# A change to a kernel

A Trainium2 kernel in raw Bass. Each change is traced through the code before it is run; then its result is given, and at the end why.

## The inputs

The reference program's inputs, by name, type and shape:

~~~text
L0_attn_x: float32 [8, 256, 256]
L0_attn_Wq: float32 [256, 2048]
L0_attn_Wk: float32 [256, 512]
L0_attn_Wv: float32 [256, 512]
L0_attn_Wo: float32 [2048, 256]
L0_attn_gq: float32 [128]
L0_attn_gk: float32 [128]
L0_ffn_gate_w: float32 [8, 256]
L0_ffn_w1: float32 [8, 176, 256]
L0_ffn_w2: float32 [8, 256, 176]
L0_ffn_w3: float32 [8, 176, 256]
L0_ffn_sw1: float32 [176, 256]
L0_ffn_sw2: float32 [256, 176]
L0_ffn_sw3: float32 [176, 256]
L0_ffn_expert_bias: float32 [8]
L0_c: float32 [8, 256]
L0_wmod: float32 [256, 1536]
L1_attn_w_q: float32 [128, 256]
L1_attn_w_k: float32 [128, 256]
L1_attn_w_v: float32 [128, 256]
L1_attn_w_o: float32 [256, 128]
L1_attn_gate: float32 [1]
L1_attn_M: float32 [128, 128]
L1_attn_z: float32 [128]
L1_ffn_norm_w: float32 [256]
L1_ffn_gate_w: float32 [16, 256]
L1_ffn_gate_b: float32 [16]
L1_ffn_w1: float32 [16, 512, 256]
L1_ffn_b1: float32 [16, 512]
L1_ffn_w2: float32 [16, 256, 256]
L1_ffn_b2: float32 [16, 256]
L1_c: float32 [8, 256]
L1_wmod: float32 [256, 1536]
~~~

## The kernel

This version passes the check below. Parts that the changes do not touch are left out, as marked.

~~~python
import numpy as np
import concourse.bass as bass
from concourse import mybir
from contextlib import ExitStack
ALU = mybir.AluOpType
ACT = mybir.ActivationFunctionType
AXX = mybir.AxisListType.X
F32 = mybir.dt.float32
BF16 = mybir.dt.bfloat16
U32 = mybir.dt.uint32
I32 = mybir.dt.int32
NB, NT, NU = 8, 16, 128
EXPERTS, TOPK = (8, 16), (2, 4)
NBLK, REG, ROW = 79, 2048 + 128, 529
# ... lines 15 to 17 left out
SIGNAL = {
    stage: name
    for name, stages in {
# ... lines 21 to 25 left out
        "dense_on_pe": "d_mm d_t d_y", "dense_on_act": "d_tanh d_at", "dense_on_dve": "d_act",
        "gain_on_pool": "f_gain f_x",
        "set_on_act": "silu_t gate_t", "set_on_dve": "b1_one gate zrow ones_v", "set_on_pool": "zeros zrow_0",
        "count_on_pe": "n_mm n_pre n_sel", "count_on_dve": "n_blk n_tab n_bi",
        "block_on_pe": "x_t h_mm y_mm", "block_on_act": "w_in x_out e_tanh", "block_on_dve": "e_a e_b e_g e_act y_out",
        "b2_on_pe": "g_t g_mm", "b2_on_dve": "g_add",
        "lin_on_pe": "qk_mm vv_mm ls_mm num o1_t wo1", "lin_on_dve": "el_min el_out ls_mask den o1", "lin_on_act": "el_exp vv_out o1_out",
        "res_on_dve": "res",
    }.items()
    for stage in stages.split()
}
ENGINE = {
    stage: (engine, float(weight))
# ... lines 39 to 54 stand in the diff
        self.eng, self.passed = eng, {}
    def wait_ge(self, sem, value):
        if self.passed.get(sem.name, 0) < value:
            self.passed[sem.name] = value
            self.eng.wait_ge(sem, value)
class Chain:
    def __init__(self, sem):
        self.sem, self.n = sem, 0
    def up(self):
        self.n += 1
        return 1
class Plan:
# ... lines 67 to 71 left out
    def add(self, stage, *key, slot=0, by=1, bank=None, first=False, last=False):
        k = (stage, *key)
        sem = SIGNAL.get(stage, stage), slot
        n = self.count[sem] = self.count.get(sem, 0) + by
# ... lines 76 to 83 left out
    def chain(self, late, steps):
        self.chains.append([late, steps, next(steps), 0.0])
# ... lines 86 to 92 left out
        bank = ask.get("bank")
# ... lines 94 to 139 left out
def do(stage, *key, **how):
    return {"do": (stage, *key), **how}
def lay_out():
    p = Plan()
    KV, LATE, EARLY, UNIT, FILL = 0.0, 0.0, 0.1, 0.1, 1.0
# ... lines 145 to 150 left out
        bk = yield do("h_t", l, b, first=True, after=([("modc_out", 0)] + [("q_mm", 8 * b - 9)] * (b >= 2) if l == 0 else [("modc_out", 1)] + [("vv_mm", b - 1)] * (b > 0)))
        yield do("h_mod", l, b, bank=bk, last=True)
    def keys(b, t):
        bk = yield do("k_mm", b, t, first=True, after=[("h_mod", 0, b), ("in", "wk")])
# ... lines 155 to 158 left out
        bk = yield do("k_t", b, t, first=True, after=[("scores", 16 * (b - 1) - 1)] * (b >= 2))
        yield do("k_out", b, t, bank=bk, last=True)
    def values(b, t):
        bk = yield do("v_mm", b, t, first=True, after=[("h_mod", 0, b), ("in", "wv")] + [("pv", 16 * (b - 1) - 1)] * (b >= 2))
# ... lines 163 to 172 left out
        bk = yield do("modc_mm", 0, first=True, after=[("in", "wmA")])
# ... lines 174 to 243 left out
        bk = yield do("f_t", 0, b, first=True, after=[("s_mm", b - 1, 1), ("d_mm", b - 1, 1, 6), ("d_mm", b - 1, 1, 7)] * prev)
# ... lines 245 to 248 left out
        bk = yield do("f_gate", 0, b, first=True)
# ... lines 250 to 259 left out
        bk = yield do("s_mm", b, i, first=True, after=[("f_ht", 0, b), ("in", "sw")] + [("s_x", b - 1, i)] * (b > 0))
        yield do("s_tanh", b, i, bank=bk)
        yield do("s_act", b, i, bank=bk, last=True)
        bk = yield do("s_t", b, i, first=True)
        yield do("s_at", b, i, bank=bk, last=True)
        bk = yield do("d_y", b, i, first=True, after=[("d_at", b, i, 0), ("d_at", b, i, 1)])
# ... lines 266 to 271 left out
        before = [("d_act", b, 0, 6 + r)] if i else [("d_act", b - 1, 1, 6 + r)] * (b > 0)
# ... lines 273 to 279 left out
        bk = yield do("d_t", b, i, h, first=True, after=[("d_act", b, i, e) for e in range(4 * h, 4 * h + 4)] + was)
# ... lines 281 to 303 left out
    def ffn1(b):
# ... lines 305 to 312 left out
        yield do("f_src", b, after=[("f_send", 1, b - 1, 1, 3), ("f_t", 1, b - 1), ("g_t", b - 1)] * prev)
        yield do("f_gb", b, aside=True)
        bk = yield do("f_t", 1, b, first=True)
        yield do("f_ht", 1, b, bank=bk, last=True)
        bk = yield do("f_gate", 1, b, first=True)
        yield do("f_top", 1, b, bank=bk, last=True)
        yield do("f_exp", b, aside=True)
        yield do("f_hot", 1, b, after=[("f_rank", 1, b - 1)] * prev)
        yield do("f_sum", 1, b, after=[("f_exp", b)])
        bk = yield do("f_rank", 1, b, first=True, after=[("f_macc", 1, b - 1)] * prev, aside=True)
        yield do("f_macc", 1, b)
        if b in (PART - 1, NB - 1):
            p.chain(LATE, spread(b // (NB - 1)))
        yield do("f_w", 1, b)
        p.chain(LATE, offsets(b))
        yield do("f_pos", 1, b, bank=bk, last=True, after=[("f_rank", 1, b)])
        for i in range(2):
            for k in range(4):
                yield do("f_send", 1, b, i, k, slot=b % 4, by=16, aside=True, after=[("f_gb", b)])
    def offsets(b):
        bk = yield do("g_t", b, first=True)
        yield do("g_out", b, bank=bk, last=True, after=[("g_mm", b - 1)] * (b > 0))
        bk = yield do("g_mm", b, first=True)
        yield do("g_add", b, bank=bk, last=True)
        yield do("f_gain", b, after=[("f_send", 1, b, 1, 3)] * (b == NB - 1))
        if b + 2 < NB:
            yield do("bc", 1, b + 2, slot=4 + b % 2, by=16, aside=True, after=[("f_gb", b)])
        yield do("f_x", b)
        yield do("store", b, by=16)
    def spread(part):
# ... lines 343 to 357 stand in the diff
        after = [("n_bi", 0), ("res", 0, NB - 1), ("store", PART - 1), ("f_send", 1, PART - 1, 1, 3)] + [("y_out", n - RINGS[0])] * (n >= RINGS[0])
        yield do("xb", n, slot=n % RINGS[0], by=16, after=after)
        if n + 1 < FIRST:
            p.chain(FILL, block(n + 1))
        yield do("x_t", n, bank=1, first=True, late=0.0, after=[("x_out", n - 1)] * (n > 0))
        yield do("x_out", n, bank=1, last=True, late=0.0, after=[("h_mm", n - 2)] * (n >= 2))
        yield do("h_mm", n, bank=2 + n % 2, first=True, after=[("w_in", n)] + [("h_mm", n - 1)] * (n > 0))
        yield do("e_a", n, bank=2 + n % 2, after=[("e_act", n - 2)] * (n >= 2) + [("e_b", n - 1)] * (n > 0))
        p.chain(FILL, clamp(n))
        yield do("e_tanh", n, after=[("e_g", n - 2)] * (n >= 2))
        yield do("e_g", n)
# ... lines 369 to 424 left out
def build(nc, I, out):
    with ExitStack() as ctx:
# ... lines 427 to 434 left out
        own = {e: ctx.enter_context(nc.semaphore(f"{e}_own")) for e in ("dve", "act")}
        def done(stage, *key):
            slot, n = plan.value[(stage, *key)]
            return sems[slot], n
        def mine(stage, *key):
            return sems[plan.value[(stage, *key)][0]]
        bank = [ctx.enter_context(nc.psum_tensor(f"bank{i}", [128, 512], F32)) for i in range(8)]
        modD = [nc.dram_tensor(f"modD{l}", (8, 1536), F32, kind="Internal").ap() for l in range(2)]
        xsD = nc.dram_tensor("xsD", (128 + 16 * REG, ROW), F32, kind="Internal").ap()
        accD = nc.dram_tensor("accD", (2048, 256), F32, kind="Internal").ap()
        zD = nc.dram_tensor("zD", (128, ROW), F32, kind="Internal").ap()
# ... lines 446 to 450 left out
        RC = RB[:, 5504:12608]
# ... lines 452 to 456 left out
        wo1 = RC[:, 6848:7104]
# ... lines 458 to 509 left out
        identb, triadd, ustrict, ones_b = (cb16[:, 128 * i:128 * i + 128] for i in range(4))
# ... lines 511 to 514 left out
        baseE = sb("baseE", [128, 16])
# ... lines 516 to 537 left out
        Macc = sb("Macc", [128, NB + 1, 16], BF16)
# ... lines 539 to 548 left out
        to = sb("to", [128, 3], U32)
# ... lines 550 to 552 left out
        zi = sb("zi", [1, 16], I32)
        bi = sb("bi", [1, 2, 2, 80], I32)
        def route(l):
            E, K = EXPERTS[l], TOPK[l]
# ... lines 557 to 572 left out
        def psum(stage, *key):
            return bank[plan.at[(stage, *key)]]
# ... lines 575 to 597 left out
        def _(sp):
# ... lines 599 to 617 left out
            sp.dma_start(gw1[:, :, :].rearrange("p c n -> p (c n)"), I["gw1"]).then_inc(L["small1"], 16)
            sp.dma_start(gb1[:, :], I["L1_ffn_gate_b"].rearrange("(a n) -> a n", a=1).broadcast_to([128, 16])).then_inc(L["small1"], 16)
            sp.dma_start(nw[:, :], I["nw"]).then_inc(L["small1"], 16)
            sp.dma_start(b1[:, :, :].rearrange("p j e -> p (j e)"), I["b1"]).then_inc(L["bias"], 16)
            sp.dma_start(b2[:, :], I["L1_ffn_b2"]).then_inc(L["bias"], 16)
            sp.dma_start(Mz[:, 0:128], I["L1_attn_M"]).then_inc(L["small1"], 16)
            sp.dma_start(Mz[:, 128:129], I["L1_attn_z"].rearrange("(p a) -> p a", a=1)).then_inc(L["small1"], 16)
            sp.dma_start(gat[:, 0:1], I["L1_attn_gate"].rearrange("(a n) -> a n", a=1).broadcast_to([128, 1])).then_inc(L["small1"], 16)
            def mod_store(l):
                on.wait_ge(*done("mod_one", l))
                sp.dma_start(modD[l], mrow[:, :]).then_inc(mine("mod_store", l), 16)
            def bc(l, b):
                on.wait_ge(*done("mod_store", l))
                if l == 0 and b < 3:
                    on.wait_ge(*done("mod_mm", 0, 2))
# ... lines 633 to 635 left out
                elif l == 1 and b >= 2:
                    on.wait_ge(*done("f_gain", b - 2))
                    on.wait_ge(*done("f_gb", b - 2))
                    on.wait_ge(*done("f_add", 1, b - 2))
                else:
                    on.wait_ge(*done("modc_mm", 1))
                sp.dma_start(BC[:, (b % 4, 4 + b % 2)[l], :], modD[l][b:b + 1, 512:1536].broadcast_to([128, 1024])).then_inc(mine("bc", l, b), 16)
            def acc_zero():
                on.wait_ge(*done("zeros"))
                sp.dma_start(accD.rearrange("(a p) n -> p a n", p=128), zz.unsqueeze(1).broadcast_to([128, 16, 256])).then_inc(mine("acc_zero"), 16)
            def zrow_store():
# ... lines 647 to 657 stand in the diff
                    for sent in sent_first():
                        on.wait_ge(*sent)
                    on.wait_ge(*done("store", PART - 1))
                    on.wait_ge(*done("res", 0, NB - 1))
                    on.wait_ge(*done("wo", NU - 1))
                    if n >= RINGS[0]:
# ... lines 664 to 671 stand in the diff
                    if n >= FIRST + RINGS[1]:
                        on.wait_ge(*done("y_out", n - RINGS[1]))
                r = sp.value_load(table(1, n), min_val=0, max_val=16 * REG)
                sp.dma_start(rows(n)[:, 0:ROW], xsD[bass.ds(r, 128), :]).then_inc(mine("xb", n), 16)
            def w2x(n):
                on.wait_ge(*done("n_bi", n >= FIRST))
                on.wait_ge(*done("res", 0, NB - 1))
                on.wait_ge(*done("wo", NU - 1))
                if n >= 4:
                    on.wait_ge(*done("y_mm", n - 4))
                r = sp.value_load(table(0, n), min_val=0, max_val=15)
                sp.dma_start(W2[:, n % 4, :, :].rearrange("p c n -> p (c n)"), I["w2b"][bass.ds(r, 1), :, :].rearrange("a p n -> p (a n)")).then_inc(mine("w2x", n), 16)
            def w12():
                on.wait_ge(*done("wo", NU - 1))
                on.wait_ge(*done("res", 0, NB - 1))
                for q in range(4):
                    sp.dma_start(W1[:, 4 * q:4 * q + 4, :, :].rearrange("p e c n -> p (e c n)"), I["w1"][:, 4096 * q:4096 * q + 4096]).then_inc(mine("w12"), 16)
            def store(b):
# ... lines 690 to 696 stand in the diff
            on.wait_ge(*done("store", NB - 1))
            on.wait_ge(*done("merge"))
        @block.tensor
        def _(pe):
            on = Once(pe)
            def clear(*stage):
                held = plan.turn[stage]
                if held is not None:
                    on.wait_ge(*done(*held))
            def h_t(l, b):
                ps, x = psum("h_t", l, b), (xnA, xnL)[l]
                on.wait_ge(*done("ln_x", 2 * l, b))
# ... lines 709 to 713 left out
                m.then_inc(mine("h_t", l, b), 1)
            def k_mm(b, t):
                ps = psum("k_mm", b, t)
                on.wait_ge(*done("h_mod", 0, b))
# ... lines 718 to 721 left out
                m.then_inc(mine("k_mm", b, t), 1)
            def v_mm(b, t):
                ps = psum("v_mm", b, t)
                on.wait_ge(*done("h_mod", 0, b))
# ... lines 726 to 730 left out
            def k_t(b, t):
# ... lines 732 to 737 left out
            def mod_mm(l, n):
# ... lines 739 to 746 left out
            def modc_mm(l):
# ... lines 748 to 754 left out
            def f_t(l, b):
# ... lines 756 to 762 left out
            def f_gate(l, b):
                v, E = route(l), EXPERTS[l]
# ... lines 765 to 772 left out
            def f_rank(l, b):
# ... lines 774 to 786 left out
            def s_mm(b, i):
# ... lines 788 to 793 left out
            def s_t(b, i):
# ... lines 795 to 799 left out
            def d_mm(b, i, e):
# ... lines 801 to 807 left out
            def d_t(b, i, h):
# ... lines 809 to 817 left out
            def d_y(b, i):
# ... lines 819 to 864 left out
            def pv(u):
# ... lines 866 to 868 left out
                on.wait_ge(*done("v_out", b, 0))
                on.wait_ge(*done("v_out", b, 1))
                pe.matmul(psum("pv", u)[:, 0:256], v[:, 0, :], PT[:, u % 2, 0:256], start=True, stop=False, skip_group_check=True)
                pe.matmul(psum("pv", u)[:, 128:256], v[:, 1, :], PT[:, u % 2, 256:384], start=False, stop=True, skip_group_check=True).then_inc(mine("pv", u), 1)
            def wo(u):
# ... lines 874 to 876 left out
                if h == 0:
                    clear("wo", u)
                for t in range(2):
                    m = pe.matmul(bank[5][:, t * 256:t * 256 + 256], OT[:, u % 2, t * 128:t * 128 + 128], Wo[:, h, :], start=(h == 0 and t == 0), stop=(h == 15), skip_group_check=True)
                m.then_inc(mine("wo", u), 1)
            def n_mm(part):
                ps, Mt = psum("n_mm", part), Macc[:, (PART, NB)[part], :]
                on.wait_ge(*done("f_macc", 1, (PART, NB)[part] - 1))
                clear("n_mm", part)
                pe.matmul(ps[0:16, 0:1], Mt, ones_b[:, 0:1], start=True, stop=True)
                pe.matmul(ps[0:1, 16:32], ones_b[:, 0:1], Mt, start=True, stop=True).then_inc(mine("n_mm", part), 1)
            def n_pre(part):
                on.wait_ge(*done("n_blk", part))
                pe.matmul(psum("n_pre", part)[0:16, 40:41], ustrict[0:16, 0:16], spb[0:16, 0:1], start=True, stop=True).then_inc(mine("n_pre", part), 1)
            def n_sel(part):
                ps, w, E = psum("n_sel", part), nw_[part], 16
                on.wait_ge(*done("n_tab", part))
                pe.matmul(ps[0:1, 0:80], w[0:E, 3:4], w[0:E, 240:320], start=True, stop=True)
                pe.matmul(ps[0:1, 80:160], onesf[0:E, :], w[0:E, 240:320], start=True, stop=True)
                pe.matmul(ps[0:1, 160:240], ecol[0:E, 0:1], w[0:E, 240:320], start=True, stop=True).then_inc(mine("n_sel", part), 1)
            def x_t(n):
                on.wait_ge(*done("xb", n))
                clear("x_t", n)
                for c in range(2):
                    m = pe.transpose(psum("x_t", n)[:, c * 128:c * 128 + 128], rows(n)[:, c * 128:c * 128 + 128], ident[:, :])
                m.then_inc(mine("x_t", n), 1)
            def h_mm(n):
                ps = psum("h_mm", n)
                on.wait_ge(*done("w_in", n))
                on.wait_ge(*done("x_out", n))
# ... lines 907 to 910 left out
                m.then_inc(mine("h_mm", n), 1)
            def y_mm(n):
                ps = psum("y_mm", n)
                on.wait_ge(*done("e_act", n))
                on.wait_ge(*done("w2x", n))
# ... lines 916 to 918 left out
                m.then_inc(mine("y_mm", n), 1)
            def g_t(b):
# ... lines 921 to 926 left out
            def g_mm(b):
# ... lines 928 to 955 left out
            def num(b, t):
# ... lines 957 to 966 left out
                m.then_inc(mine("num", b, t), 1)
            def o1_t(b):
                on.wait_ge(*done("o1", b, 1))
                clear("o1_t", b)
                for t in range(2):
                    m = pe.transpose(psum("o1_t", b)[:, t * 128:t * 128 + 128], o1b[:, t, :], ident[:, :])
                m.then_inc(mine("o1_t", b), 1)
            def wo1_mm(b):
                on.wait_ge(*done("o1_out", b))
                clear("wo1", b)
                for t in range(2):
                    m = pe.matmul(psum("wo1", b)[:, t * 256:t * 256 + 256], O1T[:, t * 128:t * 128 + 128], wo1[:, :], start=True, stop=True)
                m.then_inc(mine("wo1", b), 1)
            run = {"h_t": h_t, "k_mm": k_mm, "v_mm": v_mm, "k_t": k_t, "mod_mm": mod_mm, "modc_mm": modc_mm, "f_t": f_t, "f_gate": f_gate, "f_rank": f_rank,
                   "s_mm": s_mm, "s_t": s_t, "d_mm": d_mm, "d_t": d_t, "d_y": d_y, "p_t": p_t, "scores": scores, "q_mm": q_mm, "q_ss": q_ss, "pv": pv, "wo": wo, "n_mm": n_mm,
                   "n_pre": n_pre, "n_sel": n_sel, "x_t": x_t, "h_mm": h_mm, "y_mm": y_mm, "g_t": g_t, "g_mm": g_mm, "qk_mm": qk_mm, "vv_mm": vv_mm, "ls_mm": ls_mm,
                   "num": num, "o1_t": o1_t, "wo1": wo1_mm}
            for stage, *key in plan.order:
                if stage in run:
                    run[stage](*key)
        @block.scalar
        def _(act):
            on = Once(act)
            act.dma_start(X[:, 0:2, :], x_v[:, 0:2, :]).then_inc(L["x0"], 16)
# ... lines 991 to 996 left out
            def tables():
# ... lines 998 to 1002 left out
                act.dma_start(ebias[:, :], I["L0_ffn_expert_bias"].rearrange("(a n) -> a n", a=1).broadcast_to([128, 8])).then_inc(L["tables"], 16)
            def h_mod(l, b):
                ps, dst = psum("h_mod", l, b), hT[:, b % 2, :, :] if l == 0 else h1
                on.wait_ge(*done("h_t", l, b))
                on.wait_ge(*done("modc_out", l))
# ... lines 1008 to 1013 left out
                m.then_inc(mine("h_mod", l, b), 1)
            def k_sq(b, t):
# ... lines 1016 to 1025 left out
            def v_out(b, t):
# ... lines 1027 to 1058 left out
            def f_sq(b):
# ... lines 1060 to 1064 left out
            def f_src(b):
# ... lines 1066 to 1074 left out
            def f_gb(b):
# ... lines 1076 to 1079 left out
            def f_ht(l, b):
# ... lines 1081 to 1092 left out
            def f_hb(l, b):
                if b:
                    on.wait_ge(*done("d_mm", b - 1, 1, 6))
                    on.wait_ge(*done("d_mm", b - 1, 1, 7))
                act.activation(hhB.rearrange("p t c n -> p (t c n)"), psum("f_hb", l, b)[:, :], ACT.Copy).then_inc(mine("f_hb", l, b), 1)
            def d_tanh(b, i, e):
                r = e % 2
                on.wait_ge(*done("d_mm", b, i, e))
                on.wait_ge(*done("f_gw", b))
# ... lines 1102 to 1105 left out
                act.activation(dt[:, r, :], psum("d_tanh", b, i, e)[:, 0:176], ACT.Tanh, scale=gh[:, i, 0, e:e + 1]).then_inc(mine("d_tanh", b, i, e), 1)
            def d_at(b, i, h):
                on.wait_ge(*done("d_t", b, i, h))
                if b or i:
                    on.wait_ge(*done("d_y", b - 1 + i, 1 - i))
                act.activation(dactT[:, h, :, :, :].rearrange("p e c n -> p (e c n)"), psum("d_at", b, i, h)[:, :].bitcast(BF16)[0:88, :], ACT.Copy).then_inc(mine("d_at", b, i, h), 1)
            def f_sig(b):
                v = route(0)
                on.wait_ge(*done("f_gate", 0, b))
                act.activation(v["sc"], pair(psum("f_sig", b)[:, 0:16]), ACT.Tanh, scale=0.5).then_inc(mine("f_sig", b), 1)
            def f_exp(b):
                v = route(1)
                on.wait_ge(*done("f_top", 1, b))
                for i in range(2):
                    m = act.activation(v["gk"][:, i, :], v["v8"][:, i, 0:4], ACT.Exp, bias=v["w"][:, 88 + i:89 + i], accum_out=v["w"][:, 90 + i:91 + i])
                m.then_inc(mine("f_exp", b), 1)
            def s_tanh(b, i):
                on.wait_ge(*done("s_mm", b, i))
                act.activation(sact[:, i, 0:176], psum("s_tanh", b, i)[:, 0:176], ACT.Tanh, scale=0.5).then_inc(mine("s_tanh", b, i), 1)
# ... lines 1125 to 1135 stand in the diff
                on.wait_ge(L["small1"], 128)
                if n >= 2:
                    on.wait_ge(*done("h_mm", n - 2))
                r = act.value_load(table(0, n), min_val=0, max_val=15)
                for c in range(2):
                    m = act.activation(WS[:, n % 2, c, :], W1[:, bass.ds(r, 1), c, :].rearrange("p a n -> p (a n)"), ACT.Copy, scale=nw[:, c:c + 1])
                m.then_inc(mine("w_in", n), 1)
            def x_out(n):
                on.wait_ge(*done("x_t", n))
                if n >= 2:
                    on.wait_ge(*done("h_mm", n - 2))
                act.activation(XT[:, n % 2, :], psum("x_out", n)[:, 0:256], ACT.Copy).then_inc(mine("x_out", n), 1)
            def e_tanh(n):
                on.wait_ge(*done("e_a", n))
                if n >= 2:
                    on.wait_ge(*done("e_g", n - 2))
                act.activation(AC[:, n % 2, :], AA[:, n % 2, :], ACT.Tanh, scale=0.851).then_inc(mine("e_tanh", n), 1)
            def g_out(b):
                on.wait_ge(*done("g_t", b))
                if b:
                    on.wait_ge(*done("g_mm", b - 1))
                act.activation(gT[:, :], psum("g_out", b)[0:16, 0:256], ACT.Copy).then_inc(mine("g_out", b), 1)
# ... lines 1158 to 1160 left out
            def vv_out(b):
                on.wait_ge(*done("vv_mm", b))
                on.wait_ge(*done("ones_v"))
                if b:
                    on.wait_ge(*done("num", b - 1, 1))
                act.activation(V1[:, :, 0:128], pair(psum("vv_out", b)[:, 0:256]), ACT.Copy).then_inc(mine("vv_out", b), 1)
            def o1_out(b):
                on.wait_ge(*done("o1_t", b))
                if b:
                    on.wait_ge(*done("wo1", b - 1))
# ... lines 1171 to 1177 stand in the diff
                    run[stage](*key)
        @block.vector
        def _(dve):
            on, ch, ex = Once(dve), Chain(own["dve"]), {}
            dve.memset(onesf[:, :], 1.0).then_inc(consts_set, 1)
            dve.memset(half[:, :], -0.5).then_inc(consts_set, 1)
            dve.memset(Macc[:, 0, :], 0.0).then_inc(macc_set, 1)
            def silu(l):
# ... lines 1186 to 1188 left out
                dve.tensor_tensor(sT[:, l, :, :], th[:, l, :, :], cT[:, l, :, :], ALU.mult).then_inc(mine("silu", l), 1)
            def modc_out(l):
                on.wait_ge(*done("modc_mm", l))
                dve.tensor_copy(modT[:, l, 0:2, :], pair(psum("modc_out", l)[:, 0:16])).then_inc(ch.sem, ch.up())
                dve.tensor_scalar(modT[:, l, 2:4, :], pair(psum("modc_out", l)[:, 16:32]), 1.0, None, ALU.add).then_inc(mine("modc_out", l), 1)
            def mod_out(l, n):
                on.wait_ge(*done("mod_mm", l, n))
                if l == 1:
                    on.wait_ge(*done("mod_store", 0))
                dve.tensor_copy(mrow[:, 512 * n:512 * n + 512], psum("mod_out", l, n)[0:8, :]).then_inc(mine("mod_out", l, n), 1)
            def mod_clamp(l, i):
                r, u = mrow[:, (512, 1280)[i]:(768, 1536)[i]], mtmp[:, 256 * i:256 * i + 256]
                on.wait_ge(*done("mod_out", l, 2))
# ... lines 1202 to 1207 left out
                dve.scalar_tensor_tensor(r, r, 0.25, u, ALU.max, ALU.mult).then_inc(mine("mod_clamp", l, i), 1)
            def mod_one(l):
                on.wait_ge(*done("mod_clamp", l, 1))
                dve.tensor_scalar(mrow[:, 1024:1280], mrow[:, 1024:1280], 1.0, None, ALU.add).then_inc(mine("mod_one", l), 1)
            def ln_var(k, b):
# ... lines 1213 to 1227 left out
                dve.tensor_scalar(rs[:, j:j + 2, 0:1], mv[:, j:j + 2, 1:2], 1e-5, None, ALU.add).then_inc(mine("ln_var", k, b), 1)
            def ln_x(k, b):
# ... lines 1230 to 1258 left out
            def f_var(b):
                w = rt[:, 1, :]
                on.wait_ge(*done("f_sq", b))
                dve.tensor_scalar(w[:, 2:4], w[:, 0:2], 1.0 / 256, 1e-5, ALU.mult, ALU.add).then_inc(mine("f_var", b), 1)
            def f_top(l, b):
                v, E = route(l), EXPERTS[l]
# ... lines 1265 to 1284 left out
            def f_hot(l, b):
                v, E, K = route(l), EXPERTS[l], TOPK[l]
# ... lines 1287 to 1301 left out
            def f_gw(b):
# ... lines 1303 to 1319 left out
            def f_sum(l, b):
# ... lines 1321 to 1325 left out
            def f_macc(l, b):
# ... lines 1327 to 1331 left out
                dve.tensor_tensor(Macc[:, b + 1, :], Macc[:, b, :], Mj[:, 2, :], ALU.add).then_inc(mine("f_macc", l, b), 1)
            def f_w(l, b):
# ... lines 1334 to 1343 left out
            def f_pos(l, b):
                v, E, K = route(l), EXPERTS[l], TOPK[l]
# ... lines 1346 to 1388 left out
            def b1_one():
                on.wait_ge(L["bias"], 32)
                dve.tensor_scalar(b1[:, 2:4, :], b1[:, 2:4, :], 1.0, None, ALU.add).then_inc(mine("b1_one"), 1)
            def g_add(b):
# ... lines 1393 to 1395 left out
                dve.tensor_tensor(hh, hh, pair(psum("g_add", b)[:, :]), ALU.add).then_inc(mine("g_add", b), 1)
            def gate():
                on.wait_ge(*done("gate_t"))
                dve.tensor_scalar(gat[:, 2:3], gat[:, 1:2], 0.5, 0.5, ALU.mult, ALU.add).then_inc(ch.sem, ch.up())
                dve.tensor_scalar(gat[:, 3:4], gat[:, 1:2], -0.5, 0.5, ALU.mult, ALU.add).then_inc(mine("gate"), 1)
            def zrow():
                on.wait_ge(*done("zrow_0"))
                on.wait_ge(L["tables"], 112)
                dve.tensor_copy(zt[:, 256:257].bitcast(U32), tokid[:, 16:17]).then_inc(mine("zrow"), 1)
# ... lines 1405 to 1427 left out
            def res(l, b):
                ps, tmp, g = psum("res", l, b), (resA, xnL)[l], BC[:, (b % 4, 4 + b % 2)[l], 0:256]
                on.wait_ge(*(done("wo", 16 * b + 15) if l == 0 else done("wo1", b)))
                on.wait_ge(*done("bc", l, b))
                if l == 1:
                    on.wait_ge(*done("h_t", 1, b))
# ... lines 1434 to 1440 left out
                m.then_inc(mine("res", l, b), 1)
            def n_blk(part):
                ps, w, E = psum("n_blk", part), nw_[part], 16
                on.wait_ge(*done("n_mm", part))
                if part:
                    on.wait_ge(*done("f_t", 1, NB - 1))
                    on.wait_ge(*done("f_gate", 1, NB - 1))
                    dve.tensor_tensor(zi[0:1, 0:E], ps[0:1, 16:16 + E], baseE[0:1, 0:E], ALU.add).then_inc(ch.sem, ch.up())
                else:
                    on.wait_ge(*done("f_add", 0, 4))
                dve.tensor_scalar(spi[0:E, 0:1], ps[0:E, 0:1], 127.0 * part, None, ALU.add).then_inc(ch.sem, ch.up())
                on.wait_ge(ch.sem, ch.n)
                dve.tensor_scalar(spi[0:E, 1:2], spi[0:E, 0:1], 7, None, ALU.logical_shift_right).then_inc(ch.sem, ch.up())
                on.wait_ge(ch.sem, ch.n)
                dve.tensor_copy(w[0:E, 0:1], spi[0:E, 1:2]).then_inc(ch.sem, ch.up())
                on.wait_ge(ch.sem, ch.n)
                if part:
                    dve.tensor_tensor(w[0:E, 0:1], w[0:E, 0:1], used[0:E, 0:1], ALU.subtract).then_inc(ch.sem, ch.up())
                    on.wait_ge(ch.sem, ch.n)
                dve.tensor_copy(spb[0:E, 0:1], w[0:E, 0:1]).then_inc(mine("n_blk", part), 1)
            def n_tab(part):
                ps, w, E = psum("n_tab", part), nw_[part], 16
                on.wait_ge(*done("n_pre", part))
                dve.tensor_copy(w[0:E, 1:2], ps[0:E, 40:41]).then_inc(ch.sem, ch.up())
                dve.tensor_tensor(w[0:E, 2:3], ps[0:E, 40:41], w[0:E, 0:1], ALU.add).then_inc(ch.sem, ch.up())
                on.wait_ge(ch.sem, ch.n)
                dve.scalar_tensor_tensor(w[0:E, 3:4], w[0:E, 1:2], -128.0, ecol[0:E, 1:2], ALU.mult, ALU.add).then_inc(ch.sem, ch.up())
                dve.tensor_scalar(w[0:E, 80:160], iotaB[0:E, :], w[0:E, 1:2], None, ALU.is_ge).then_inc(ch.sem, ch.up())
                dve.tensor_scalar(w[0:E, 160:240], iotaB[0:E, :], w[0:E, 2:3], None, ALU.is_ge).then_inc(ch.sem, ch.up())
                on.wait_ge(ch.sem, ch.n)
                if part:
                    dve.scalar_tensor_tensor(w[0:E, 3:4], used[0:E, 0:1], 128.0, w[0:E, 3:4], ALU.mult, ALU.add).then_inc(ch.sem, ch.up())
                else:
                    dve.tensor_scalar(used[0:E, 1:2], w[0:E, 1:2], -1.0, float(FIRST), ALU.mult, ALU.add).then_inc(ch.sem, ch.up())
                    on.wait_ge(ch.sem, ch.n)
                    dve.scalar_tensor_tensor(used[0:E, 0:1], used[0:E, 1:2], 0.0, w[0:E, 0:1], ALU.max, ALU.min).then_inc(ch.sem, ch.up())
                on.wait_ge(ch.sem, ch.n)
                dve.tensor_tensor(w[0:E, 240:320], w[0:E, 80:160], w[0:E, 160:240], ALU.subtract).then_inc(mine("n_tab", part), 1)
            def n_bi(part):
                ps, w = psum("n_bi", part), nw_[part]
                on.wait_ge(*done("n_sel", part))
# ... lines 1482 to 1484 left out
                dve.tensor_tensor(bi[0:1, part, 1, :], ps[0:1, 0:80], w[0:1, 320:400], ALU.add).then_inc(mine("n_bi", part), 1)
            def expert(n):
                on.wait_ge(*done("n_bi", n >= FIRST))
                return dve.value_load(table(0, n), min_val=0, max_val=15)
            def e_a(n):
                if n in (0, FIRST):
                    ex[n] = expert(n)
                on.wait_ge(*done("b1_one"))
# ... lines 1493 to 1496 left out
                    m = dve.tensor_scalar(AA[:, n % 2, 128 * j:128 * j + 128], psum("e_a", n)[:, 128 * j:128 * j + 128], b1[:, j, bass.ds(ex[n], 1)], 7.0, ALU.add, ALU.min)
                m.then_inc(mine("e_a", n), 1)
            def e_b(n):
# ... lines 1500 to 1502 left out
                    m = dve.tensor_scalar(AB[:, n % 3, 128 * j:128 * j + 128], psum("e_b", n)[:, 256 + 128 * j:384 + 128 * j], b1[:, 2 + j, bass.ds(ex[n], 1)], 8.0, ALU.add, ALU.min)
# ... lines 1504 to 1506 left out
            def e_g(n):
                r = n % 2
                on.wait_ge(*done("e_tanh", n))
                dve.scalar_tensor_tensor(AA[:, r, :], AC[:, r, :], 1.0, AA[:, r, :], ALU.add, ALU.mult).then_inc(mine("e_g", n), 1)
            def e_act(n):
                on.wait_ge(*done("e_g", n))
                on.wait_ge(*done("e_b", n))
                dve.scalar_tensor_tensor(AB[:, n % 3, :], AB[:, n % 3, :], -6.0, AA[:, n % 2, :], ALU.max, ALU.mult).then_inc(mine("e_act", n), 1)
            def y_out(n):
# ... lines 1516 to 1521 left out
                dve.scalar_tensor_tensor(YB[:, n % 3, :], psum("y_out", n)[:, 0:256], rows(n)[:, bass.ds(ex[n] + 257, 1)], rows(n)[:, 273:529], ALU.mult, ALU.mult).then_inc(mine("y_out", n), 1)
            def ones_v():
# ... lines 1524 to 1529 left out
            def el_out(b):
                on.wait_ge(*done("el_exp", b))
                if b:
                    on.wait_ge(*done("num", b - 1, 1))
# ... lines 1534 to 1538 left out
            def den(b, t):
                ps = psum("den", b, t)
                on.wait_ge(*done("num", b, t))
                dve.tensor_scalar(dn[:, t, 0:1], ps[:, 384:385], 1e-6, None, ALU.add).then_inc(ch.sem, ch.up())
                m = dve.tensor_scalar(dn[:, t, 1:2], ps[:, 128:129], 1e-6, None, ALU.add)
                if t == 1:
# ... lines 1545 to 1549 left out
                    on.wait_ge(*done("gate"))
                    m = dve.tensor_tensor(dn[:, :, 4:6], dn[:, :, 2:4], gat[:, 2:4].unsqueeze(1).broadcast_to([128, 2, 2]), ALU.mult)
# ... lines 1552 to 1554 left out
                on.wait_ge(*done("den", b, 1))
                dve.tensor_scalar(o1b[:, t, :], ps[:, 0:128], dn[:, t, 5:6], None, ALU.mult).then_inc(ch.sem, ch.up())
                on.wait_ge(ch.sem, ch.n)
                dve.scalar_tensor_tensor(o1b[:, t, :], ps[:, 256:384], dn[:, t, 4:5], o1b[:, t, :], ALU.mult, ALU.add).then_inc(mine("o1", b, t), 1)
            run = {"silu": silu, "modc_out": modc_out, "mod_out": mod_out, "mod_clamp": mod_clamp, "mod_one": mod_one, "ln_var": ln_var, "ln_x": ln_x,
                   "f_mul": f_mul, "f_add": f_add, "f_var": f_var, "f_top": f_top, "f_hot": f_hot, "f_gw": f_gw, "d_act": d_act, "f_sum": f_sum, "f_macc": f_macc, "f_w": f_w,
                   "f_pos": f_pos, "s_act": s_act, "s_x": s_x, "k_var": k_var, "k_n": k_n, "k_out": k_out, "b1_one": b1_one, "g_add": g_add,
                   "gate": gate, "zrow": zrow, "q_out": q_out, "q_var": q_var, "s_max": s_max, "s_rec": s_rec, "res": res,
                   "n_blk": n_blk, "n_tab": n_tab, "n_bi": n_bi, "e_a": e_a, "e_b": e_b, "e_g": e_g, "e_act": e_act, "y_out": y_out, "ones_v": ones_v,
                   "el_min": el_min, "el_out": el_out, "ls_mask": ls_mask, "den": den, "o1": o1}
            for stage, *key in plan.order:
                if stage in run:
                    run[stage](*key)
        @block.gpsimd
        def _(pool):
            on = Once(pool)
            pool.dma_start(cb16[:, :], I["cb16"]).then_inc(L["cb16"], 16)
# ... lines 1572 to 1575 left out
            def ln_rs(k, b):
                on.wait_ge(*done("ln_var", k, b))
# ... lines 1578 to 1586 left out
            def f_rs(b):
                on.wait_ge(*done("f_var", b))
# ... lines 1589 to 1601 left out
            def f_gain(b):
                v = route(1)
                on.wait_ge(*done("g_add", b))
                pool.tensor_tensor(v["hh"], v["hh"], row(1, b, 768), ALU.mult).then_inc(mine("f_gain", b), 1)
            def f_x(b):
                x = X[:, 2 * b:2 * b + 2, :]
                on.wait_ge(*done("f_gain", b))
                pool.tensor_tensor(x, x, route(1)["hh"], ALU.add).then_inc(mine("f_x", b), 1)
            def f_send(l, b, i, k):
                on.wait_ge(*done("f_pos", 1, b))
                on.wait_ge(*done("f_w", 1, b))
                on.wait_ge(*done("f_gb", b))
                pool.indirect_dma_start(xsD[:, :], bass.IndirectOffsetOnAxis(pu[:, i, k:k + 1], 0), route(1)["src"][:, i, 0:ROW], None).then_inc(mine("f_send", l, b, i, k), 16)
            def zeros():
                pool.memset(zz, 0.0).then_inc(mine("zeros"), 1)
            def zrow_0():
                on.wait_ge(L["wo"], 16)
                pool.dma_start(w13[:, :, :, :].rearrange("p c e n -> p c (e n)"), I["w13"].rearrange("(c p) n -> p c n", c=2)).then_inc(L["w0"], 16)
                pool.dma_start(w2[:, :, :, :].rearrange("p c e n -> p c (e n)"), I["w2"].rearrange("(c p) n -> p c n", c=2)).then_inc(L["w0"], 16)
                pool.memset(zt, 0.0).then_inc(mine("zrow_0"), 1)
            def y_add(n):
                on.wait_ge(*done("y_out", n))
                on.wait_ge(*done("acc_zero"))
                on.wait_ge(*done("store", (PART if n < FIRST else NB) - 1))
                if n >= 2:
                    on.wait_ge(*done("y_add", n - 2))
                pool.indirect_dma_start((out_r, accD)[n % 2], bass.IndirectOffsetOnAxis(to[:, n % 3:n % 3 + 1], 0), YB[:, n % 3, :], None,
                                        bounds_check=2047, oob_is_err=False, compute_op=ALU.add).then_inc(mine("y_add", n), 16)
            def merge():
                on.wait_ge(*done("y_add", NBLK - 2))
                on.wait_ge(*done("y_add", NBLK - 1))
# ... lines 1633 to 1686 left out
~~~

## The check

Each version is built for the chip and then run in the instruction-level simulator with its race detector on. The run must end, and the outputs must be finite and agree with the reference within bounds. A version can fail by a data race, a semaphore race, a deadlock, NaN or inf, wrong values, a read of memory that it has not written, or a refusal by the build. The simulator fills memory that was never written with NaN and refuses most reads of bytes that still belong to an earlier tile.

## Change 1, to the kernel above

~~~diff
--- before.py
+++ after.py
@@ -39,16 +39,16 @@
     for engine, stages in {
         "PE": "n_mm .25 n_pre .2 n_sel .95 x_t .25 h_mm 1.8 y_mm .95 g_t .25 g_mm .95 h_t .45 k_mm 1.72 v_mm 1.72 k_t .45 mod_mm 1.72 modc_mm 3.6 f_t .45 f_gate .9 f_rank .4 s_mm 1.2 s_t .22 d_mm .3 d_t .5 d_y 2.7 "
               "p_t .33 scores .78 q_mm 1.73 q_ss .9 pv .65 wo .87 qk_mm 1.73 vv_mm .87 ls_mm .65 num .56 o1_t .22 wo1 .87",
-        "ACT": "pad_act 1.2 w_in 1.95 x_out .38 e_tanh .43 g_out .4 h_mod 1.05 k_sq 1.6 v_out .6 f_ht .62 f_hb .62 f_sig .2 f_sq .9 f_src .9 f_gb .6 f_exp .7 s_tanh .3 s_at .38 d_tanh .32 d_at .95 "
+        "ACT": "w_in 1.95 x_out .38 e_tanh .43 g_out .4 h_mod 1.05 k_sq 1.6 v_out .6 f_ht .62 f_hb .62 f_sig .2 f_sq .9 f_src .9 f_gb .6 f_exp .7 s_tanh .3 s_at .38 d_tanh .32 d_at .95 "
                "silu_t .3 gate_t .2 s_exp 1.15 p_tout .5 p_norm .82 o_out .4 el_exp .64 vv_out .4 o1_out .4",
         "DVE": "n_blk .9 n_tab 1.0 n_bi .5 e_a .65 e_b .7 e_g .43 e_act .43 y_out .5 g_add .75 silu .4 b1_one .1 gate .2 zrow .13 ones_v .06 mod_out .7 mod_clamp 1.5 mod_one .3 modc_out .3 ln_var 1.25 ln_x .76 f_var .2 f_top 1.05 f_hot .75 f_gw .5 f_sum .3 f_macc .2 f_w .9 f_pos .95 "
                "s_act .72 s_x .88 d_act .7 k_var .18 k_n .7 k_out .75 q_out .7 q_var .18 s_max .84 s_rec .18 res 1.7 el_min .7 el_out .7 ls_mask .56 den .65 o1 .7",
         "POOL": "y_add 1.6 zeros .3 zrow_0 1.9 ln_rs .75 k_rs 1.05 q_rs 1.05 f_rs .75 q_sq 1.08 f_mul 1.3 f_add 1.3 f_gain 1.1 f_x 1.15 f_send 1.2",
-        "SP": "pad_sp 1.2 w12 2.0 xb 1.2 w2x 1.2 store .1 bc .1 mod_store .1 acc_zero 2.8 zrow_store 8.0",
+        "SP": "pad 1.2 w12 2.0 xb 1.2 w2x 1.2 store .1 bc .1 mod_store .1 acc_zero 2.8 zrow_store 8.0",
     }.items()
     for stage, weight in zip(stages.split()[::2], stages.split()[1::2])
 }
-HOP, LANDING = 0.2, {"bc": 5.0, "mod_store": 4.0, "pad_sp": 3.0, "pad_act": 3.0, "w12": 22.0, "xb": 3.2, "w2x": 3.5, "y_add": 4.0, "f_send": 3.0, "store": 4.0}
+HOP, LANDING = 0.2, {"bc": 5.0, "mod_store": 4.0, "pad": 3.0, "w12": 22.0, "xb": 3.2, "w2x": 3.5, "y_add": 4.0, "f_send": 3.0, "store": 4.0}
 LANDED = {"x0": 4.5, "cT": 4.0, "wmA": 6.0, "wk": 10.0, "wv": 11.5, "wq": 17.0, "wo": 24.0, "x": 30.0, "wmB": 45.0, "wm1": 50.0, "sw": 55.0, "small1": 55.0, "tables": 20.0, "w0": 60.0}
 class Once:
     def __init__(self, eng):
@@ -343,15 +343,14 @@
         bk = yield do("n_mm", part, first=True, after=[("s_x", PART - 1, 1)] + [("f_t", 1, NB - 1), ("f_gate", 1, NB - 1)] * part)
         yield do("n_blk", part, bank=bk)
         if part:
-            p.chain(LATE, fill_up(0))
-            p.chain(LATE, fill_up(1))
+            p.chain(LATE, fill_up())
         yield do("n_pre", part, bank=bk)
         yield do("n_tab", part, bank=bk)
         yield do("n_sel", part, bank=bk)
         yield do("n_bi", part, bank=bk, last=True)
-    def fill_up(i):
-        for ex in range(i, 16, 2):
-            yield do("pad_sp" if i == 0 else "pad_act", ex, by=16, aside=True)
+    def fill_up():
+        for ex in range(16):
+            yield do("pad", ex, by=16, aside=True)
     def last_weights():
         yield do("w12", by=64, after=[("wo", NU - 1), ("res", 0, NB - 1)])
     def block(n):
@@ -647,11 +646,11 @@
                 on.wait_ge(*done("zrow"))
                 sp.dma_start(zD, zt).then_inc(mine("zrow_store"), 16)
                 sp.dma_start(xsD[0:128, :], zt).then_inc(mine("zrow_store"), 16)
-            def pad_sp(ex):
+            def pad(ex):
                 on.wait_ge(*done("n_blk", 1))
                 on.wait_ge(*done("zrow_store"))
                 r = sp.value_load(zi[0:1, ex:ex + 1], min_val=128, max_val=128 + 16 * REG - 128)
-                sp.dma_start(xsD[bass.ds(r, 128), :], zD).then_inc(mine("pad_sp", ex), 16)
+                sp.dma_start(xsD[bass.ds(r, 128), :], zD).then_inc(mine("pad", ex), 16)
             def xb(n):
                 if n < FIRST:
                     on.wait_ge(*done("n_bi", 0))
@@ -664,8 +663,7 @@
                         on.wait_ge(*done("y_out", n - RINGS[0]))
                 else:
                     on.wait_ge(*done("n_bi", 1))
-                    on.wait_ge(*done("pad_sp", 14))
-                    on.wait_ge(*done("pad_act", 15))
+                    on.wait_ge(*done("pad", 15))
                     for sent in all_sent():
                         on.wait_ge(*sent)
                     on.wait_ge(*done("wo1", NB - 1))
@@ -690,7 +688,7 @@
                 on.wait_ge(*done("f_x", b))
                 sp.dma_start(out_v[:, b, :, :], X[:, 2 * b:2 * b + 2, :]).then_inc(mine("store", b), 16)
             run = {"mod_store": mod_store, "bc": bc, "acc_zero": acc_zero, "zrow_store": zrow_store,
-                   "pad_sp": pad_sp, "xb": xb, "w12": w12, "w2x": w2x, "store": store}
+                   "pad": pad, "xb": xb, "w12": w12, "w2x": w2x, "store": store}
             for stage, *key in plan.order:
                 if stage in run:
                     run[stage](*key)
@@ -1125,11 +1123,6 @@
             def s_at(b, i):
                 on.wait_ge(*done("s_t", b, i))
                 act.activation(actT[:, i, :, :], psum("s_at", b, i)[0:88, 0:256].rearrange("p (c n) -> p c n", c=2), ACT.Copy, scale=0.5).then_inc(mine("s_at", b, i), 1)
-            def pad_act(ex):
-                on.wait_ge(*done("n_blk", 1))
-                on.wait_ge(*done("zrow_store"))
-                r = act.value_load(zi[0:1, ex:ex + 1], min_val=128, max_val=128 + 16 * REG - 128)
-                act.dma_start(xsD[bass.ds(r, 128), :], zD).then_inc(mine("pad_act", ex), 16)
             def w_in(n):
                 on.wait_ge(*done("n_bi", n >= FIRST))
                 on.wait_ge(*done("w12"))
@@ -1171,7 +1164,7 @@
                 act.activation(O1T, psum("o1_out", b)[:, 0:256], ACT.Copy).then_inc(mine("o1_out", b), 1)
             junk_own = Chain(own["act"])
             run = {"silu_t": silu_t, "h_mod": h_mod, "k_sq": k_sq, "v_out": v_out, "s_exp": s_exp, "p_tout": p_tout, "p_norm": p_norm, "o_out": o_out, "gate_t": gate_t, "f_sq": f_sq,
-                   "f_src": f_src, "f_gb": f_gb, "f_ht": f_ht, "f_hb": f_hb, "d_tanh": d_tanh, "d_at": d_at, "f_sig": f_sig, "f_exp": f_exp, "s_tanh": s_tanh, "s_at": s_at, "pad_act": pad_act, "w_in": w_in, "x_out": x_out, "g_out": g_out,
+                   "f_src": f_src, "f_gb": f_gb, "f_ht": f_ht, "f_hb": f_hb, "d_tanh": d_tanh, "d_at": d_at, "f_sig": f_sig, "f_exp": f_exp, "s_tanh": s_tanh, "s_at": s_at, "w_in": w_in, "x_out": x_out, "g_out": g_out,
                    "e_tanh": e_tanh, "el_exp": el_exp, "vv_out": vv_out, "o1_out": o1_out}
             for stage, *key in plan.order:
                 if stage in run:
~~~

### Trace

1. The diff, hunk by hunk.
 - Weights: ACT loses `pad_act`, and SP's `pad_sp 1.2` becomes `pad 1.2`. `LANDING` gets one `pad` entry.
 - Plan: two chains `fill_up(0)` and `fill_up(1)` become one, yielding `pad` for ex = 0..15 with `by=16`.
 - SP: `pad_sp(ex)` is renamed `pad(ex)`. It touches `zi`, `zD`, `xsD` and a semaphore.
 - `xb(n)` for n >= FIRST: the two waits `pad_sp 14` and `pad_act 15` become one on `pad 15`.
 - SP `run` table: key renamed.
 - ACT: `pad_act` is removed with its waits, its value_load and its DMA.
 - ACT `run` table: key removed.

2. Names. `ENGINE` is built from the weights, so `pad` belongs to SP. `LANDING` holds `pad`. `SIGNAL` has no `pad` among its printed entries, so `SIGNAL.get(stage, stage)` gives "pad", slot 0. SP's `run` holds `"pad": pad`, and the loop over `plan.order` calls `run[stage](*key)` with the one key ex. The printed lines of the new version hold no `pad_sp` or `pad_act`. Lines 369 to 424 of the plan are left out, so an old name there cannot be excluded.

3. Coverage of experts. Before, `range(0, 16, 2)` and `range(1, 16, 2)` gave 0,2,..,14 and 1,3,..,15. Now `range(16)` gives 0,1,..,15. All sixteen regions are still padded once, so no row of a last partial block loses its zero fill.

4. Semaphore values. `count[sem] = count.get(sem, 0) + by`: ex 0 has value 16, ex 7 has 128, ex 15 has 256. One generator yields them, so 15 is the last placed. Could `done("pad", 15)` be met by other increments? The sixteen DMAs run on shared engines and may finish out of order, and an intermediate value would name no particular DMA. The only printed wait is for 256, however, which is the sum of every increment, so it passes only after all sixteen have landed. The Trainium skill's page "DMA: Bandwidth & Descriptors" warns that two DMAs sharing one semaphore can meet a partial count. That warning concerns a wait below the total, and 256 is the total. A wait on `pad 14` (240) would have been unsafe, but none exists.

5. Do the pads collide with each other now that they share one queue? Issue order on SP gives no completion order, so only addresses can separate them. `zi` is `ps[0:1, 16:32] + baseE`, that is, each expert's base plus its count. `xsD` has 128 + 16·2176 rows, and `REG = 2048 + 128`. With regions starting at 128 + ex·2176, ex 0 with count 0 writes rows 128..255. With count 2048 it writes 2176..2303, and region 1 starts at 2304. Ex 15 with count 2048 starts at 128 + 32640 + 2048 = 34816. The value_load's maximum is 128 + 34816 - 128 = 34816, and the write ends at row 34943 of 34944. The values of `baseE` are in left-out lines; the bounds and `REG` fit this layout. The regions are disjoint, and the DMAs only share a read of `zD`.

6. Pads against the other users of `xsD`. `f_send` writes rows below base + count, while a pad begins exactly at base + count. Early `xb` blocks read only full blocks: with `part` 0, `spi` is count + 0, shifted right by 7, so rows up to 128·floor(count/128) of the partial count. `used` is capped by that same number through `ALU.min`. A pad starts at the final count, which is no smaller. No overlap appears, whichever queue issues the pad.

7. Inputs of each pad. `on.wait_ge(*done("n_blk", 1))` precedes the value_load. In `n_blk(1)` the `zi` write increments `ch.sem`, the chain then does `on.wait_ge(ch.sem, ch.n)`, and the final instruction increments the `n_blk` signal. `zi` is therefore complete for every ex. `done("zrow_store")` covers both the `zD` store and the store to rows 0..127. `Once` may skip repeated waits on SP, which is sound because SP has already passed them in order. `zi` is written only when `part` is 1, so no later write catches ex 15's load.

8. The late reader. `xb(FIRST)` reads 128 rows, possibly part pad. It waits for `n_bi 1`, pad 256, `all_sent()` and `wo1`. The former pair 128 + 128 and the new 256 cover the same DMAs. The middle and last late blocks issue later on SP, after the same threshold has been passed.

9. Can SP block itself? It would if `xb(n)` with n >= FIRST stood before a pad in `plan.order`, since SP would wait for 256 while pad 15 sat behind it. Pads now take 16 × 1.2 = 19.2 units on SP against 9.6 before, so their places move. The printed `block` starts its successor only while `n + 1 < FIRST`, so it does not launch the late blocks. The code placing those is left out and its order is not shown. No printed dependency was dropped there. This is the residual risk.

10. Could a pad itself be stuck? `fill_up()` is chained after `yield do("n_blk", part, bank=bk)` returns, so `n_blk(1)` is already placed. Its producers (`n_mm`, `f_macc`, `f_t`, `f_gate`) lie earlier in the order. `store` may have pads ahead of it, which delays it but forms no cycle with stages placed earlier.

11. Waits that vanish from ACT: `n_blk 1` and `zrow_store`. ACT's neighbours include `w_in`, `x_out` and `e_tanh`. `w_in(n)` waits on its own for `n_bi`, `w12` and `h_mm n-2`; `x_out` for `x_t` and `h_mm n-2`; `e_tanh` for `e_a` and `e_g n-2`; `vv_out` for `vv_mm`, `ones_v` and `num`; `o1_out` for `o1_t` and `wo1`. None leans on the removed pair. `n_bi(1)` follows `n_blk(1)` through `n_pre`, `n_tab` and `n_sel`, so table loads on ACT stay ordered.

12. A changed timing model may reassign PSUM banks. Consumers look banks up through `plan.at`, and PE openers such as `x_t`, `o1_t` and `n_mm` call `clear`, which waits for `plan.turn`. A different turnover is guarded by the new plan's own values.

13. Legality. SP already issues DMAs with `bass.ds(r, ...)` and value_loads in `xb` and `w2x`. A store on the HWDGE path of SP is the same form as before. Eight more loads join the 158 that 79 blocks already make. A pad of 128 rows of 529 floats stays far from the 65,535 descriptors per engine.

14. Weighing. No fault is found in the printed lines. The riskiest new access is the late `xb` read of rows written by formerly ACT-issued pads, closed by `on.wait_ge(*done("pad", 15))` at 256, the full sum. What remains is the unseen placement of late blocks (a possible deadlock) or a stale name. The forecast is a pass.

Verdict before the run: it passes the check (chance of passing: 91 in 100).

### Result

The version passed the check.

## Why change 1 passed

A near version failed with a semaphore race:

~~~text
SemaphoreRace: Pool (I-21427) waits for semaphore $175 pad_0 >= 16, which can be met by SP (I-296) (incremented it to 16) and also by SP (I-506) (incremented it to 256): on hardware the wait may pass after either.
~~~

From that version to this one (the hunks that bear on the fault; 10 others are left out):

~~~diff
--- before.py
+++ after.py
@@ -650,10 +648,8 @@
                 sp.dma_start(xsD[0:128, :], zt).then_inc(mine("zrow_store"), 16)
             def pad(ex):
-                on.wait_ge(*done("n_end"))
+                on.wait_ge(*done("n_blk", 1))
                 on.wait_ge(*done("zrow_store"))
-                for sent in [done("f_send", 1, b, 1, 3) for b in range(3, NB - 1)]:
-                    on.wait_ge(*sent)
-                r = sp.value_load(zi[0:1, ex:ex + 1], min_val=128, max_val=128 + 16 * REG - 384)
-                sp.dma_start(xsD[bass.ds(r, 384), 0:257].rearrange("(a p) n -> a p n", a=3), zD[:, 0:257].unsqueeze(0).broadcast_to([3, 128, 257])).then_inc(mine("pad", ex), 16)
+                r = sp.value_load(zi[0:1, ex:ex + 1], min_val=128, max_val=128 + 16 * REG - 128)
+                sp.dma_start(xsD[bass.ds(r, 128), :], zD).then_inc(mine("pad", ex), 16)
             def xb(n):
                 if n < FIRST:
@@ -668,4 +664,5 @@
                 else:
                     on.wait_ge(*done("n_bi", 1))
+                    on.wait_ge(*done("pad", 15))
                     for sent in all_sent():
                         on.wait_ge(*sent)
@@ -1613,7 +1605,4 @@
                 on.wait_ge(*done("f_w", 1, b))
                 on.wait_ge(*done("f_gb", b))
-                if b == NB - 1:
-                    for ex in range(16):
-                        on.wait_ge(*done("pad", ex))
                 pool.indirect_dma_start(xsD[:, :], bass.IndirectOffsetOnAxis(pu[:, i, k:k + 1], 0), route(1)["src"][:, i, 0:ROW], None).then_inc(mine("f_send", l, b, i, k), 16)
             def zeros():
~~~

The place most easily broken is the completion count. All sixteen `pad(ex)` DMAs now increment one semaphore, from 16 to 256. DMAs in flight can finish in any order, so a value below 256 names no particular pad. The only printed wait, in `xb(n)` for n >= FIRST, is `on.wait_ge(*done("pad", 15))`. It asks for 256, the sum of all sixteen increments, so it can be met only when every pad has landed.

The near version shows what that choice prevents. Its Pool `f_send` for the last b ran `for ex in range(16): on.wait_ge(*done("pad", ex))`. The first of these is the reported `pad_0 >= 16`. The message says SP (I-296), which incremented it to 16, and SP (I-506), which incremented it to 256, can both meet it. That the latter is the `pad` 15 DMA is likely, from its value. That version's loop also ended with a wait for 256, yet the checker refused the partial one. The rule comes from the message; the DMA page supports it with its warning about two DMAs sharing one semaphore.

The rest holds too. Both `fill_up` halves covered experts 0 to 15, as `range(16)` does, and `pad` keeps its `n_blk` and `zrow_store` waits.

The trace in hindsight. The forecast was right. Step 4 decided it: 16 × 16 = 256 is the full sum, and it noted that a wait for `pad 14` (240) would be unsafe. The near run bears this out with a wait for 16. Recounted: 128 + 15·2176 + 2048 = 34816, last row 34943 of 34944; 8 × 16 = 128 per former queue; 16 × 1.2 = 19.2; 79 × 2 = 158 loads. Steps 5 and 6 leaned on the unseen `baseE` values, step 9 on the unseen placement of late blocks, and step 2 could not exclude a stale name in left-out lines. The pass settles the stale name and the deadlock doubt for this build, and shows no race in the run; it settles nothing about the chip.

To carry over. When DMAs from two queues are merged onto one semaphore, check every wait on it: with all of them possibly in flight, only a wait for the sum of all increments names what has landed, and a wait for one DMA's partial count is a semaphore race when an increment that it does not count is ordered neither after the wait nor after the increments that it counts.
